# A change to a kernel

A Trainium2 kernel in raw Bass. Each change is traced through the code before it is run; then its result is given, and at the end why.

## The inputs

From the reference program:

~~~python
kernel_name = 'mk_macaron_d1_jaxref_r4_b3d023'
~~~

The reference program's inputs, by name, type and shape:

~~~text
L0_attn_x: float32 [2, 4096, 256]
L0_attn_Wk: float32 [256, 256]
L0_attn_bk: float32 [256]
L0_attn_Wv: float32 [256, 256]
L0_attn_bv: float32 [256]
L0_attn_ln_g: float32 [256]
L0_attn_ln_b: float32 [256]
L0_attn_Wo: float32 [256, 256]
L0_attn_bo: float32 [256]
L0_ffn_W_r: float32 [256, 256]
L0_ffn_W_k: float32 [256, 256]
L0_ffn_W_v: float32 [256, 256]
L0_ffn_mu_r: float32 [256]
L0_ffn_mu_k: float32 [256]
~~~

## The kernel

This version passes the check below. Parts that the changes do not touch are left out, as marked.

~~~python
from contextlib import ExitStack
import concourse.bass as bass
from concourse import mybir
F32 = mybir.dt.float32
F32R = mybir.dt.float32r
BF16 = mybir.dt.bfloat16
I32 = mybir.dt.int32
ALU = mybir.AluOpType
ACT = mybir.ActivationFunctionType
P = 128
LN_EPS = 1e-5
NORM_EPS = 1e-12
STAT = 6
def need(engine, semaphore, count):
    if isinstance(count, int) and count <= 0:
        return
    engine.wait_ge(semaphore, count)
def rounds(engine, n, before, peel, body):
    def has(done, left):
        return lambda b, d: b + d >= -2 * done and b + d < 2 * (left + 1)
# ... lines 21 to 33 left out
    return bass.AP(tensor=first.tensor, offset=first.offset,
                   ap=[list(first.ap[0]), [(c - a) * n, 2], [(b - a) * n, 2], [1, n]])
def at(j, b, d):
    return j + (b + d) // 2, (b + d) % 2
def macaron(nc, x, w_kv, w_o, w_r, w_k, w_v, columns, out):
    B, L, D = x.shape
    FC = D // P
    NT = L // P
    Q = D // 4
    CT = 4
    CW = CT * P
    NJ = NT // CT
    NP = NT // 2
    NS = B * NJ
    MS = B * NP
    assert B == 2 and D == 2 * P and L % CW == 0
    with ExitStack() as ctx:
        def sb(name, shape, dt=F32):
            return ctx.enter_context(nc.sbuf_tensor(name, shape, dt))
        def sem(name):
            return ctx.enter_context(nc.semaphore(name))
        res = sb("res", [P, B * NT * D])
        wkv = sb("wkv", [P, FC, 2 * D])
        wo = sb("wo", [P, FC, D])
        wffn = sb("wffn", [P, 3, FC, D])
        wffn_hi = sb("wffn_hi", [P, 2, FC, D], F32R)
        wffn_lo = sb("wffn_lo", [P, 2, FC, D], F32R)
        cols = sb("cols", [P, 7 * FC])
        lng, lnb = (cols[:, i * FC:(i + 1) * FC] for i in (2, 3))
        cols_less_one = sb("cols_less_one", [P, 2 * FC])
        mur_less_one, muk_less_one = (cols_less_one[:, i * FC:(i + 1) * FC] for i in range(2))
        bias = cols[:, 4 * FC:]
        bias_rest = sb("bias_rest", [P, 3 * FC])
        bias_part = sb("bias_part", [P, 2, 3 * FC], BF16)
        bias_lines = sb("bias_lines", [P, 3 * FC, P])
        bias3 = sb("bias3", [P, 3 * D], BF16)
        ones = sb("ones", [P, P], BF16)
# ... lines 71 to 76 stand in the diff
        minus_half = sb("minus_half", [P, CT])
        minus_one = sb("minus_one", [P, CT])
        eps_tile = sb("eps_tile", [P, CT])
        least = sb("least", [P, 1])
# ... lines 81 to 88 left out
        xn = sb("xn", [P, 2, CT, D])
# ... lines 90 to 99 left out
        gating_buffers = sb("gating_buffers", [P, 2, CT * D])
        gate, gated = (gating_buffers[:, i, :].rearrange("p (t n) -> p t n", n=D) for i in range(2))
        x_st = sb("x_st", [P, CT, STAT])
        x_mv = sb("x_mv", [P, CT, 2])
        x_moments = sb("x_moments", [P, B, NT, 2])
        x_var = sb("x_var", [P, B, NT])
        x_std = sb("x_std", [P, B, NT])
        x_rstd = sb("x_rstd", [P, B, NT])
        x_shift = sb("x_shift", [P, B, NT])
# ... lines 109 to 121 stand in the diff
        kinv = sb("kinv", [P, 2, Q])
        khat = sb("khat", [P, 2, 2, D])
        bprod = xn[:, :, :, :].rearrange("p i t (c n) -> p i (t c) n", n=Q)
        rprod = gating_buffers[:, :, :].rearrange("p i (c n) -> p i c n", n=Q)
        bhalf = sb("bhalf", [P, 2, 2, D])
        rhalf = sb("rhalf", [P, 2, 2, D])
        bound = kact[:, :, :].rearrange("p b (t n) -> p b t n", n=D)
        ret = sb("ret", [P, 2, 2, D])
        normed = sb("normed", [P, 2, D])
        normedT = sb("normedT", [P, FC, 2 * P])
        bank = [ctx.enter_context(nc.psum_tensor(f"bank{i}", [P, 2, 512], F32)) for i in range(4)]
        k_ps, v_ps = bank[1][:, :, :], bank[3][:, :, :]
        transpose_banks, receptance_banks = ([bank[i][:, :, :], bank[2 - i][:, :, :]] for i in (0, 2))
        v_flat = v_ps.rearrange("p h n -> p (h n)")
        v_tok = v_ps.rearrange("p h (t n) -> p (h t) n", n=D)
        t_bank = bank[0][:, 0, :].rearrange("p (f t) -> p f t", f=FC)
        o_bank = bank[0][:, 1, :].rearrange("p (t n) -> p t n", t=2)
        keys = bank[1][:, 0, :].rearrange("p (t n) -> p t n", t=2)
        rt_bank = bank[1][:, 1, :].rearrange("p (f t) -> p f t", f=FC)
        values = [bank[2][:, b, :].rearrange("p (t n) -> p t n", t=2) for b in range(2)]
        memory = [bank[3][:, b, 0:D] for b in range(2)]
        def tiles(tile, n):
            return res[:, bass.ds(tile * D, n * D)].rearrange("p (t n) -> p t n", n=D)
        def rows(dram, b, j, n):
            return dram[b, bass.ds(j * (n * P), n * P), :].rearrange("(t p) n -> p t n", p=P)
        consts_in = sem("consts_in")
        wo_in = sem("wo_in")
        wkv_in = sem("wkv_in")
        consts_pool = sem("consts_pool")
        setup = sem("setup")
        lnb_folded = sem("lnb_folded")
        bias_lines_ready = sem("bias_lines_ready")
# ... lines 154 to 159 stand in the diff
        x_in = [sem(f"x_in{b}") for b in range(2)]
        x_out = [sem(f"x_out{b}") for b in range(2)]
        FFN_SEMS = ["st_done", "stats_done", "var_done", "rstd_done", "shift_done", "xn_done", "T_done", "carry_done", "xnT_done",
# ... lines 163 to 169 stand in the diff
        def for_tiles(name):
            return [sem(f"m_{name}{i}_done") for i in range(2)]
        bprod_done, bhalf_done, bound_done = for_tiles("bprod"), for_tiles("bhalf"), for_tiles("bound")
        rprod_done, rhalf_done, ret_done = for_tiles("rprod"), for_tiles("rhalf"), for_tiles("ret")
        upto_done, after_done = for_tiles("upto"), for_tiles("after")
        def x_ready(engine, stage, b, j):
            if stage == 0:
# ... lines 177 to 185 left out
        def bind_halves(engine, j, b, i):
            s = 2 * j + b
            engine.wait_ge(bprod_done[i], s + 1)
            need(engine, bound_done[i], s)
            p = bprod[:, i, :, :]
            engine.tensor_tensor(quarters(bhalf[:, i, 0, :]), picked(p, BIND_PLUS), picked(p, BIND_MINUS), ALU.subtract)
            engine.tensor_tensor(quarters(bhalf[:, i, 1, :]), picked(p, BIND_REST[0]), picked(p, BIND_REST[1]),
                                 ALU.add).then_inc(bhalf_done[i], 1)
        def bind_total(engine, j, b, i):
            s = 2 * j + b
            engine.wait_ge(bhalf_done[i], s + 1)
            need(engine, after_done[i], s - 1)
            engine.tensor_tensor(bound[:, b, i, :], bhalf[:, i, 0, :], bhalf[:, i, 1, :], ALU.add).then_inc(bound_done[i], 1)
# ... lines 199 to 201 left out
        def ret_halves(engine, j, b, i):
# ... lines 203 to 207 left out
            engine.tensor_tensor(quarters(rhalf[:, i, 1, :]), picked(p, RET_REST[0]), picked(p, RET_REST[1]),
                                 ALU.add).then_inc(rhalf_done[i], 1)
        def ret_total(engine, j, b, i):
# ... lines 211 to 213 left out
            engine.tensor_tensor(ret[:, b, i, :], rhalf[:, i, 0, :], rhalf[:, i, 1, :], ALU.add).then_inc(ret_done[i], 1)
        def key_low(engine, ops, e, j, b):
            s = 2 * j + b
            engine.wait_ge(e["xkhi_done"], s + 1)
            ops.tensor_tensor(xk_lo[:, :, :], xk[:, :, :], xk_hi[:, :, :].bitcast(F32),
                              ALU.subtract).then_inc(e["xklo_done"], 1)
        @block.sync
        def _(sp):
# ... lines 222 to 228 left out
            sp.dma_start(wo[:, :, :], w_o.rearrange("(f p) n -> p f n", p=P)).then_inc(wo_in, 16)
            w_kv_rows = w_kv.rearrange("(f p) n -> p f n", p=P)
            sp.dma_start(wkv[:, :, 0:2 * Q], w_kv_rows[:, :, 0:2 * Q]).then_inc(wkv_in, 16)
            sp.dma_start(wkv[:, :, 2 * Q:3 * Q], w_kv_rows[:, :, 3 * Q:4 * Q]).then_inc(wkv_in, 16)
            sp.dma_start(wkv[:, :, 3 * Q:4 * Q], w_kv_rows[:, :, 2 * Q:3 * Q]).then_inc(wkv_in, 16)
            sp.dma_start(wkv[:, :, D:], w_kv_rows[:, :, D:]).then_inc(wkv_in, 16)
# ... lines 235 to 246 left out
            for h in range(2):
                sp.wait_ge(last_done, h + 1)
                sp.dma_start(rows(out, 1, 2 * NJ - 2 + h, CT // 2),
                             tiles(2 * NT - CT + h * CT // 2, CT // 2)).then_inc(x_out[1], 16)
            sp.wait_ge(x_out[0], 16 * NJ)
            sp.wait_ge(x_out[1], 16 * (NJ + 1))
        @block.vector
        def _(dve):
# ... lines 255 to 260 left out
            def split_weights_high():
                dve.wait_ge(consts_in, 16 * 4)
                nc.vector.tensor_scalar(cols_less_one[:, :], cols[:, 0:2 * FC], -1.0, None, ALU.add)
                nc.vector.tensor_scalar(wffn[:, 2, :, :], wffn[:, 2, :, :], 0.5, None, ALU.mult)
                own(nc.vector.tensor_copy(wffn_hi[:, :, :, :], wffn[:, 0:2, :, :]))
            def split_weights_low(first, end):
                nc.vector.tensor_tensor(wffn_lo[:, first:end, :, :], wffn[:, first:end, :, :],
                                        wffn_hi[:, first:end, :, :].bitcast(F32), ALU.subtract).then_inc(weights_ready, 1)
            def prepare_memory():
                dve.wait_ge(lnb_folded, 1)
                own(nc.vector.tensor_tensor(bias[:, 2 * FC:], v_ps[:, 0, 0:FC], bias[:, 2 * FC:], ALU.add))
                own(nc.vector.tensor_copy(bias_part[:, 0, :], bias))
                nc.vector.tensor_copy(bias_lines[:, :, 0], bias_part[:, 0, :])
                own(nc.vector.tensor_tensor(bias_rest[:, :], bias, bias_part[:, 0, :], ALU.subtract))
                own(nc.vector.tensor_copy(bias_part[:, 1, :], bias_rest[:, :]))
                nc.vector.tensor_copy(bias_lines[:, :, 32], bias_part[:, 1, :])
# ... lines 277 to 284 stand in the diff
                r_tok = receptance_banks[stage].rearrange("p h (t n) -> p (h t) n", n=D)
                def stats(j, b):
                    x_ready(dve, stage, b, j)
                    t = tiles(b * NT + j * CT, CT)
                    for i in range(CT):
                        last = nc.vector.bn_stats(st[:, b, i, :], t[:, i, :])
                    last.then_inc(e["st_done"], 1)
                def aggregate(j, b):
                    for i in range(CT):
                        last = nc.vector.bn_aggr(mv[:, b, i, :], st[:, b, i, :])
                    last.then_inc(e["stats_done"], 1)
                def difference(j, b):
                    s = 2 * j + b
                    dve.wait_ge(e["xnT_done"], s + 1)
                    need(dve, e["xr_done"], FC * s)
                    nc.vector.tensor_tensor(diff[:, :, :], xT_ps, xnT[:, b, :, 0:CW], ALU.subtract).then_inc(e["diff_done"], 1)
                def mix(j, b, f, dst, mu_less_one, read, done):
                    s = 2 * j + b
                    dve.wait_ge(e["diff_done"], s + 1)
                    for semaphore, each in read:
                        need(dve, e[semaphore], each * s)
                    nc.vector.scalar_tensor_tensor(dst[:, f, :], diff[:, f, :], mu_less_one[:, f:f + 1], xT_ps[:, f, :],
                                                   ALU.mult, ALU.add).then_inc(e[done], 1)
                def square(j, b, o):
                    s = 2 * j + b
                    dve.wait_ge(e["relu_done"], 2 * s + o + 1)
                    need(dve, e["v_done"], 2 * s)
                    nc.vector.tensor_tensor(kact[:, o, :], relu_k[:, o, :], k_ps[:, o, :], ALU.mult).then_inc(e["kact_done"], 1)
                def gating(j, b):
# ... lines 314 to 316 left out
                    need(dve, e["res_done"], s)
                    nc.vector.tensor_tensor(gated, v_tok, gate, ALU.mult).then_inc(e["gated_done"], 1)
# ... lines 319 to 322 left out
                def own_wait(s):
                    need(dve, e["shift_done"], s - 1)
                    dve.wait_ge(e["st_done"], s + 1)
# ... lines 326 to 330 left out
                def memory_stats(j, b):
                    s = 2 * j + b
                    dve.wait_ge(e["res_done"], s + 1)
                    t = tiles(b * NT + j * CT, CT)
                    for i in range(CT):
# ... lines 336 to 347 stand in the diff
                    mix_key(0, 0, 1)
                    meanwhile()
                    mix_receptance(0, 0, 0)
                    mix_receptance(0, 0, 1)
                    key_low(dve, nc.vector, e, 0, 0)
                def body(j, has):
                    for b in range(2):
                        nj, nb = at(j, b, 1)
                        mixing = has(b, 1)
                        first = not has(b, -1)
                        if has(b, -1):
                            gating(*at(j, b, -1))
# ... lines 360 to 372 left out
                        if stage == 0 and has(b, -1):
                            memory_stats(*at(j, b, -1))
                def steps():
# ... lines 376 to 378 left out
                def last_blocks():
                    dve.wait_ge(e["gate_done"], NS)
                    dve.wait_ge(e["res_done"], NS - 1)
                    for h in range(2):
                        span = slice(h * CT // 2, (h + 1) * CT // 2)
                        dve.wait_ge(e["v_done"], 2 * (NS - 1) + h + 1)
                        nc.vector.tensor_tensor(gated[:, span, :], v_tok[:, span, :], gate[:, span, :],
                                                ALU.mult).then_inc(e["gated_done"], 1)
                        dve.wait_ge(e["gated_done"], NS + h)
                        t = tiles(2 * NT - CT + h * CT // 2, CT // 2)
                        nc.vector.tensor_tensor(t, t, gated[:, span, :], ALU.add).then_inc(last_done, 1)
                return stats_of, memory_stats, first_mix, steps, last_gating, last_blocks
            def mem():
                def x_variance(n, first, end):
                    dve.wait_ge(m["x_moments_done"], 2 * (end // CT))
                    nc.vector.tensor_scalar(x_var[:, :, first:end], x_moments[:, :, first:end, 1], LN_EPS, None,
                                            ALU.add).then_inc(m["x_var_done"], 1)
                def x_scales(n, first, end):
                    dve.wait_ge(m["x_std_done"], n + 1)
                    nc.vector.reciprocal(x_rstd[:, :, first:end], x_std[:, :, first:end]).then_inc(m["x_rstd_done"], 1)
                    dve.wait_ge(m["x_rstd_done"], n + 1)
                    nc.vector.tensor_scalar(x_gain[:, :, first:end], x_rstd[:, :, first:end], 1.0, None, ALU.add)
                    nc.vector.scalar_tensor_tensor(x_shift[:, :, first:end], x_moments[:, :, first:end, 0], -1.0,
                                                   x_rstd[:, :, first:end], ALU.mult, ALU.mult).then_inc(m["x_scales_done"], 1)
                def ln_stats(j, b):
                    s = 2 * j + b
                    need(dve, m["normed_done"], s - 1)
                    for i in range(2):
                        dve.wait_ge(ret_done[i], s + 1)
                        nc.vector.bn_stats(n_st[:, b, i, :], ret[:, b, i, :]).then_inc(m["st_done"], 1)
                def ln_moments(j, b):
                    s = 2 * j + b
# ... lines 411 to 427 stand in the diff
                def key_sum(j, b):
# ... lines 429 to 436 stand in the diff
                    need(dve, m["khat_done"], s)
                    nc.vector.reciprocal(kinv[:, :, :], knorm[:, :, :]).then_inc(m["kinv_done"], 1)
                def key_unit(j, b):
                    s = 2 * j + b
                    dve.wait_ge(m["kinv_done"], s + 1)
                    dve.wait_ge(m["ksq_done"], s + 1)
                    need(dve, rprod_done[1], s - 1)
                    nc.vector.tensor_tensor(khat[:, b, :, :].rearrange("p t (c n) -> p t c n", n=Q),
                                            keys.rearrange("p t (c n) -> p t c n", n=Q),
                                            kinv[:, :, :].unsqueeze(2).to_broadcast([P, 2, 4, Q]), ALU.mult).then_inc(m["khat_done"], 1)
                def all_products(dst, b, i, of, done):
                    nc.vector.tensor_tensor(
                        dst[:, i, :, :].rearrange("p (a b) n -> p a b n", a=4),
                        of.rearrange("p (a n) -> p a n", n=Q).unsqueeze(2).to_broadcast([P, 4, 4, Q]),
                        khat[:, b, i, :].rearrange("p (b n) -> p b n", n=Q).unsqueeze(1).to_broadcast([P, 4, 4, Q]),
                        ALU.mult).then_inc(done, 1)
                def bind(j, b, i):
# ... lines 454 to 456 left out
                    need(dve, bound_done[i], s)
                    all_products(bprod, b, i, values[b][:, i, :], bprod_done[i])
                def retrieve(j, b, i):
                    s = 2 * j + b
                    need(dve, ret_done[i], s)
# ... lines 462 to 472 left out
                def store_x(j, b):
# ... lines 474 to 477 left out
                    nc.vector.tensor_tensor(t, o_bank, t, ALU.add).then_inc(m["x_done"], 1)
                def body(j, has, start_last):
                    for b in range(2):
                        behind = has(b, -1)
                        if not has(b, 1):
                            start_last()
                        if has(b, 1):
                            key_unit(*at(j, b, 1))
                            bind(*at(j, b, 1), 0)
                        retrieve(j, b, 0)
                        if behind:
                            ln_stats(*at(j, b, -1))
                        if has(b, 1):
                            bind(*at(j, b, 1), 1)
                        if behind:
                            own_stats(*at(j, b, -1))
# ... lines 494 to 508 stand in the diff
                    rounds(dve, NP, 2, 2, lambda j, has: body(j, has, start_last))
                def last_layernorm():
                    store_x(NP - 2, 1)
# ... lines 512 to 520 stand in the diff
                return x_variance, x_scales, first_bind, steps, last_layernorm, last_store
            stats_of, memory_stats, first_mix, ffn_steps, last_gating, _ = ffn(0)
            x_variance, x_scales, first_bind, mem_steps, last_layernorm, last_store = mem()
            nc.vector.memset(ones[:, :], 1.0)
            stats_of(0, 0)
            split_weights_high()
            split_weights_low(0, 1)
            stats_of(0, 1)
# ... lines 529 to 534 stand in the diff
            x_scales(0, 0, NT - CT)
            memory_stats(NJ - 1, 1)
            x_variance(1, NT - CT, NT)
            first_bind()
            x_scales(1, NT - CT, NT)
            stats_of, _, first_mix, ffn_steps, _, last_blocks = ffn(1)
# ... lines 541 to 547 left out
            ffn_steps()
            last_blocks()
        @block.scalar
        def _(act):
            tables = 0
            def load_table(function):
                nonlocal tables
                need(act, table_loaded, tables)
                nc.scalar.activation(spare_act[:, :], eps_tile[:, 0:1], function).then_inc(table_loaded, 1)
                tables += 1
            def ffn(stage):
                e = ffn_sems[stage]
                xT_ps = transpose_banks[stage]
                r_tok = receptance_banks[stage].rearrange("p h (t n) -> p (h t) n", n=D)
                def evict_xT(j, b, first):
                    s = 2 * j + b
                    act.wait_ge(e["T_done"], s + 1)
                    need(act, e["diff_done"], s - 1)
                    if not first:
                        nc.scalar.copy(xnT[:, b, :, 0:1], xnT[:, b, :, CW:CW + 1]).then_inc(e["carry_done"], 1)
                        act.wait_ge(e["carry_done"], s - 1)
                    nc.scalar.copy(xnT[:, b, :, 1:CW + 1], xT_ps).then_inc(e["xnT_done"], 1)
                def normalize(j, b):
                    s = 2 * j + b
                    act.wait_ge(e["shift_done"], s + 1)
                    need(act, e["T_done"], s - 1)
                    t = tiles(b * NT + j * CT, CT)
                    for i in range(CT):
                        last = nc.scalar.activation(xn[:, b, i, :], t[:, i, :], ACT.Identity, bias=shift[:, b, i:i + 1],
                                                    scale=rstd[:, b, i:i + 1])
                    last.then_inc(e["xn_done"], 1)
                def key_high(j, b):
                    s = 2 * j + b
                    act.wait_ge(e["xk_done"], FC * (s + 1))
                    need(act, e["k_done"], 2 * s)
                    nc.scalar.copy(xk_hi[:, :, :], xk[:, :, :]).then_inc(e["xkhi_done"], 1)
                def receptance_high(j, b):
                    s = 2 * j + b
                    act.wait_ge(e["xr_done"], FC * (s + 1))
                    need(act, e["r_done"], s)
                    nc.scalar.copy(xr_hi[:, :, :], xr[:, :, :]).then_inc(e["xrhi_done"], 1)
                def relu(j, b, o):
                    s = 2 * j + b
# ... lines 591 to 596 stand in the diff
                    need(act, e["gated_done"], s)
                    nc.scalar.activation(gate, r_tok, ACT.Sigmoid).then_inc(e["gate_done"], 1)
                def first_block(before_key, after_key):
                    evict_xT(0, 0, True)
                    normalize(0, 1)
# ... lines 602 to 606 left out
                    if stage == 1:
                        load_table(ACT.Sigmoid)
                def body(j, has):
                    for b in range(2):
# ... lines 611 to 616 stand in the diff
                            normalize(1, 0)
                        if has(b, 1):
                            key_high(*at(j, b, 1))
                            receptance_high(*at(j, b, 1))
                        sigmoid(j, b)
                        if has(b, 2):
# ... lines 623 to 636 stand in the diff
                    t = tiles(b * NT + j * 2, 2)
                    for i in range(2):
                        last = nc.scalar.activation(m_xn[:, i, :], t[:, i, :], ACT.Identity, bias=x_shift[:, b, bass.ds(j * 2 + i, 1)],
                                                    scale=x_rstd[:, b, bass.ds(j * 2 + i, 1)])
                    last.then_inc(m["xn_done"], 1)
                def add_normalized(j, b):
                    t = tiles(b * NT + j * 2, 2)
                    for i in range(2):
                        last = nc.scalar.activation(t[:, i, :], t[:, i, :], ACT.Identity, bias=x_shift[:, b, bass.ds(j * 2 + i, 1)],
                                                    scale=x_gain[:, b, bass.ds(j * 2 + i, 1)])
                    last.then_inc(m["res_done"], 1)
                def evict_xT(j, b):
                    s = 2 * j + b
                    act.wait_ge(m["T_done"], s + 1)
                    need(act, m["V_done"], s)
                    nc.scalar.copy(m_xnT[:, :, :], t_bank).then_inc(m["xnT_done"], 1)
                def key_square(j, b):
# ... lines 654 to 660 stand in the diff
                    nc.scalar.activation(above[:, :, :], ksum[:, :, :], ACT.Relu, bias=minus_least[:, :]).then_inc(m["above_done"], 1)
                    act.wait_ge(m["above_done"], s + 1)
                    need(act, m["kinv_done"], s)
# ... lines 664 to 674 stand in the diff
                    act.wait_ge(m["nT_done"], s + 1)
# ... lines 676 to 681 stand in the diff
                    normalize(0, 0)
                    evict_xT(0, 0)
                    add_normalized(0, 0)
                    normalize(0, 1)
                    key_square(0, 0)
                    evict_xT(0, 1)
                    key_norm(0, 0)
                    add_normalized(0, 1)
# ... lines 690 to 695 stand in the diff
                    for b in range(2):
                        ahead, behind = has(b, 2), has(b, -2)
                        if behind:
                            ret_normalize(j - 1, b)
                        if ahead:
                            evict_xT(j + 1, b)
                        if behind:
# ... lines 703 to 706 left out
                        if has(b, -1):
                            std(*at(j, b, -1))
                        if ahead:
                            key_norm(j + 1, b)
                        if has(b, 3):
                            normalize(*at(j, b, 3))
                def steps():
                    rounds(act, NP, 2, 2, body)
                def last_but_one():
                    evict_nT(NP - 1, 0)
                def last_layernorm():
                    std(NP - 1, 1)
                    ret_normalize(NP - 1, 1)
                    evict_nT(NP - 1, 1)
# ... lines 721 to 727 stand in the diff
            act.wait_ge(bias_rows_ready, 1)
            nc.scalar.copy(bias3[:, 0:2 * Q], v_flat[:, 0:2 * Q])
            nc.scalar.copy(bias3[:, 2 * Q:3 * Q], v_flat[:, 3 * Q:4 * Q])
            nc.scalar.copy(bias3[:, 3 * Q:4 * Q], v_flat[:, 2 * Q:3 * Q])
            nc.scalar.copy(bias3[:, D:], v_flat[:, D:3 * D]).then_inc(bias_rows_ready, 1)
# ... lines 733 to 739 stand in the diff
            first_block(last_but_one, last_layernorm)
            ffn_steps()
        @block.gpsimd
        def _(pool):
            def prepare():
# ... lines 745 to 750 stand in the diff
                nc.gpsimd.memset(minus_half[:, :], -0.5)
                nc.gpsimd.memset(minus_one[:, :], -1.0)
                nc.gpsimd.memset(eps_tile[:, :], LN_EPS)
                nc.gpsimd.memset(least[:, :], NORM_EPS ** 2)
                nc.gpsimd.memset(minus_least[:, :], -NORM_EPS ** 2)
                nc.gpsimd.iota(pos[:, :], pattern=[[P, NT]], base=1, channel_multiplier=1).then_inc(consts_pool, 1)
# ... lines 757 to 764 left out
            def ffn(stage):
                e = ffn_sems[stage]
                xT_ps = transpose_banks[stage]
                r_tok = receptance_banks[stage].rearrange("p h (t n) -> p (h t) n", n=D)
                def inverse_std(j, b):
                    s = 2 * j + b
                    pool.wait_ge(e["stats_done"], s + 1)
                    need(pool, e["xn_done"], s - 1)
                    nc.gpsimd.tensor_tensor(minus_mean[:, b, :], mv[:, b, :, 0], minus_one[:, :], ALU.mult)
                    nc.gpsimd.tensor_tensor(rstd[:, b, :], mv[:, b, :, 1], eps_tile[:, :], ALU.add).then_inc(e["var_done"], 1)
                    pool.wait_ge(e["var_done"], s + 1)
                    nc.gpsimd.tensor_tensor(rstd[:, b, :], rstd[:, b, :], minus_half[:, :], ALU.pow).then_inc(e["rstd_done"], 1)
                    pool.wait_ge(e["rstd_done"], s + 1)
                    nc.gpsimd.tensor_tensor(shift[:, b, :], minus_mean[:, b, :], rstd[:, b, :], ALU.mult).then_inc(e["shift_done"], 1)
                def receptance_low(j, b):
                    s = 2 * j + b
                    pool.wait_ge(e["xrhi_done"], s + 1)
                    nc.gpsimd.tensor_tensor(xr_lo[:, :, :], xr[:, :, :], xr_hi[:, :, :].bitcast(F32),
                                            ALU.subtract).then_inc(e["xrlo_done"], 1)
                def residual(j, b):
                    s = 2 * j + b
                    pool.wait_ge(e["gated_done"], s + 1)
                    t = tiles(b * NT + j * CT, CT)
                    nc.gpsimd.tensor_tensor(t, t, gated, ALU.add).then_inc(e["res_done"], 1)
                def first_block():
                    receptance_low(0, 0)
                    inverse_std(1, 0)
                def body(j, has):
                    for b in range(2):
                        if has(b, 3):
                            inverse_std(*at(j, b, 3))
                        if has(b, -1):
                            residual(*at(j, b, -1))
                        if has(b, 1):
                            key_low(pool, nc.gpsimd, e, *at(j, b, 1))
                            receptance_low(*at(j, b, 1))
                def steps():
                    rounds(pool, NJ, 1, 2, body)
                    if stage == 0:
                        residual(NJ - 1, 1)
                return inverse_std, first_block, steps
            def mem():
# ... lines 807 to 810 left out
                def body(j, has):
                    for b in range(2):
                        if has(b, -1):
                            ret_sum(nc.gpsimd, *at(j, b, -1), 1)
                        if has(b, 1):
                            bind_sum(nc.gpsimd, *at(j, b, 1), 0)
                        ret_sum(nc.gpsimd, j, b, 0)
                        if has(b, 1):
                            bind_sum(nc.gpsimd, *at(j, b, 1), 1)
                rounds(pool, NP, 2, 2, body)
            inverse_std, first_block, ffn_steps = ffn(0)
            inverse_std(0, 0)
            inverse_std(0, 1)
            first_block()
            ffn_steps()
            mem()
            inverse_std, first_block, ffn_steps = ffn(1)
            inverse_std(0, 0)
            inverse_std(0, 1)
            ret_sum(nc.gpsimd, NP - 1, 1, 1)
            first_block()
            ffn_steps()
        @block.tensor
        def _(pe):
            def fold_bias():
                pe.wait_ge(consts_in, 16 * 4)
                pe.wait_ge(wo_in, 16)
                for o in range(FC):
                    for f in range(FC):
                        last = nc.tensor.matmul(v_ps[:, 0, o:o + 1], wo[:, f, o * P:(o + 1) * P], lnb[:, f:f + 1],
# ... lines 841 to 846 stand in the diff
                last.then_inc(bias_rows_ready, 1)
            def parts(out_ap, high, low, f_high, f_low):
                n = 3 * FC
                k = 0
                for f in range(FC):
                    for w, v in ((high, f_high), (low, f_high), (high, f_low)):
                        last = nc.tensor.matmul(out_ap, w(f), v(f), start=k == 0, stop=k == n - 1)
                        k += 1
                return last
            def ffn(stage):
                e = ffn_sems[stage]
                xT_ps = transpose_banks[stage]
                r_tok = receptance_banks[stage].rearrange("p h (t n) -> p (h t) n", n=D)
                def transposes(j, b):
                    s = 2 * j + b
                    pe.wait_ge(e["xn_done"], s + 1)
                    need(pe, e["xnT_done"], s)
                    need(pe, e["xr_done"], FC * s)
                    for f in range(FC):
                        for i in range(CT):
                            last = nc.tensor.transpose(xT_ps[:, f, i * P:(i + 1) * P], xn[:, b, i, f * P:(f + 1) * P], ident[:, :])
                    last.then_inc(e["T_done"], 1)
                def key(j, b):
                    s = 2 * j + b
                    pe.wait_ge(e["xklo_done"], s + 1)
                    need(pe, e["kact_done"], 2 * s)
# ... lines 873 to 876 left out
                def by_token(dst, x, w, first=0, end=CT):
                    for i in range(first, end):
                        for f in range(FC):
                            last = nc.tensor.matmul(dst[:, i, :], x[:, f, i * P:(i + 1) * P], wffn[:, w, f, :],
                                                    start=f == 0, stop=f == FC - 1)
                    return last
                def receptance(j, b):
                    s = 2 * j + b
                    pe.wait_ge(e["xrlo_done"], s + 1)
                    need(pe, e["gate_done"], s)
                    for i in range(CT):
                        last = parts(r_tok[:, i, :],
                                     lambda f: xr_hi[:, f, i * P:(i + 1) * P], lambda f: xr_lo[:, f, i * P:(i + 1) * P],
                                     lambda f: wffn_hi[:, 1, f, :], lambda f: wffn_lo[:, 1, f, :])
                    last.then_inc(e["r_done"], 1)
                def value(j, b):
                    s = 2 * j + b
                    pe.wait_ge(e["kact_done"], 2 * s + 2)
                    need(pe, e["gated_done"], s)
                    by_token(v_tok, kact, 2, 0, CT // 2).then_inc(e["v_done"], 1)
                    by_token(v_tok, kact, 2, CT // 2, CT).then_inc(e["v_done"], 1)
                def body(j, has):
                    for b in range(2):
                        first = not has(b, -1)
                        key(j, b)
                        if stage == 0 and first:
                            pe.wait_ge(weights_ready, 2)
                        if stage == 1 and first:
                            pe.wait_ge(m["x_done"], MS)
# ... lines 906 to 911 stand in the diff
                def steps():
                    rounds(pe, NJ, 1, 2, body)
                return transposes, steps
            def mem(ffn_transposes):
                def transposes(j, b):
                    s = 2 * j + b
                    pe.wait_ge(m["xn_done"], s + 1)
                    need(pe, m["xnT_done"], s)
                    for f in range(FC):
                        for i in range(2):
                            last = nc.tensor.transpose(t_bank[:, f, i * P:(i + 1) * P], m_xn[:, i, f * P:(f + 1) * P], ident[:, :])
                    last.then_inc(m["T_done"], 1)
                def project(dst, col, done):
                    for i in range(2):
                        for f in range(FC):
                            nc.tensor.matmul(dst[:, i, :], m_xnT[:, f, i * P:(i + 1) * P], wkv[:, f, col:col + D],
                                             start=f == 0, stop=False)
                        last = nc.tensor.matmul(dst[:, i, :], ones[:, :], bias3[:, col:col + D], start=False, stop=True)
                    last.then_inc(done, 1)
                def project_keys(j, b):
                    s = 2 * j + b
                    pe.wait_ge(m["xnT_done"], s + 1)
                    need(pe, m["khat_done"], s)
                    project(keys, 0, m["K_done"])
                def project_values(j, b):
                    s = 2 * j + b
                    need(pe, bprod_done[1], s - 1)
                    project(values[b], D, m["V_done"])
# ... lines 940 to 949 left out
                def ret_transposes(j, b):
                    s = 2 * j + b
                    pe.wait_ge(m["normed_done"], s + 1)
                    need(pe, m["normedT_done"], s)
                    for f in range(FC):
                        for i in range(2):
                            last = nc.tensor.transpose(rt_bank[:, f, i * P:(i + 1) * P], normed[:, i, f * P:(f + 1) * P], ident[:, :])
                    last.then_inc(m["nT_done"], 1)
                def output(j, b):
                    s = 2 * j + b
                    pe.wait_ge(m["normedT_done"], s + 1)
                    need(pe, m["x_done"], s)
                    for i in range(2):
                        for f in range(FC):
                            nc.tensor.matmul(o_bank[:, i, :], normedT[:, f, i * P:(i + 1) * P], wo[:, f, :],
                                             start=f == 0, stop=False)
# ... lines 966 to 972 stand in the diff
                    project_keys(0, b)
                    if b == 0:
                        pe.wait_ge(ffn_sems[0]["gate_done"], NS)
                    project_values(0, b)
# ... lines 977 to 979 left out
                def body(j, has):
                    for b in range(2):
                        sum_upto(j, b, 0)
                        if has(b, -1):
                            sum_after(*at(j, b, -1), 1)
# ... lines 985 to 998 left out
                rounds(pe, NP, 2, 2, body)
# ... lines 1000 to 1004 left out
            transposes, ffn_steps = ffn(0)
# ... lines 1006 to 1012 left out
            transposes, ffn_steps = ffn(1)
# ... lines 1014 to 1043 left out
~~~

## The check

Each version is built for the chip and then run in the instruction-level simulator with its race detector on. The run must end, and the outputs must be finite and agree with the reference within bounds. A version can fail by a data race, a semaphore race, a deadlock, NaN or inf, wrong values, a read of memory that it has not written, or a refusal by the build. The simulator fills memory that was never written with NaN and refuses most reads of bytes that still belong to an earlier tile.

## Change 1, to the kernel above

~~~diff
--- before.py
+++ after.py
@@ -71,6 +71,7 @@
         ident = sb("ident", [P, P])
         upto = sb("upto", [P, P])
         after = sb("after", [P, P])
+        mean_of = sb("mean_of", [P, P])
         zeros = sb("zeros", [P, D])
         pos = sb("pos", [P, NT], I32)
         eps_pos = sb("eps_pos", [P, NT])
@@ -109,13 +110,11 @@
         x_gain = sb("x_gain", [P, B, NT])
         n_st = sb("n_st", [P, 2, 2, STAT])
         n_mv = sb("n_mv", [P, 2, 2, 2])
-        n_var = sb("n_var", [P, 2, 2])
         n_std = sb("n_std", [P, 2, 2])
         n_rstd = sb("n_rstd", [P, 2, 2])
-        n_shift = sb("n_shift", [P, 2, 2])
         m_xn = sb("m_xn", [P, 2, D])
         m_xnT = sb("m_xnT", [P, FC, 2 * P])
-        ksq = sb("ksq", [P, 2, D])
+        ksq = sb("ksq", [P, 2, Q, 4])
         ksum = sb("ksum", [P, 2, Q])
         above = sb("above", [P, 2, Q])
         knorm = sb("knorm", [P, 2, Q])
@@ -154,6 +153,7 @@
         bias_rows_ready = sem("bias_rows_ready")
         weights_ready = sem("weights_ready")
         mem_ready = sem("mem_ready")
+        wo_scaled = sem("wo_scaled")
         shift_zeroed = sem("shift_zeroed")
         table_loaded = sem("table_loaded")
         last_done = sem("last_done")
@@ -163,7 +163,7 @@
                     "diff_done", "xk_done", "xkhi_done", "xklo_done", "xr_done", "xrhi_done", "xrlo_done", "k_done",
                     "relu_done", "kact_done", "r_done", "gate_done", "v_done", "gated_done", "res_done"]
         ffn_sems = [{n: sem(f"f{i}_{n}") for n in FFN_SEMS} for i in range(2)]
-        MEM_SEMS = ["x_st_done", "x_mv_done", "x_moments_done", "x_var_done", "x_std_done", "x_rstd_done", "x_scales_done", "st_done", "mv_done", "var_done", "std_done", "rstd_done", "scales_done", "xn_done", "T_done", "xnT_done",
+        MEM_SEMS = ["x_st_done", "x_mv_done", "x_moments_done", "x_var_done", "x_std_done", "x_rstd_done", "x_scales_done", "st_done", "mv_done", "std_done", "rstd_done", "xn_done", "T_done", "xnT_done",
                     "res_done", "K_done", "V_done", "ksq_done", "ksum_done", "above_done", "knorm_done",
                     "kinv_done", "khat_done", "normed_done", "nT_done", "normedT_done", "O_done", "x_done"]
         m = {n: sem(f"m_{n}") for n in MEM_SEMS}
@@ -277,8 +277,12 @@
                 nc.vector.tensor_tensor(bias_lines[:, :, 64], bias_rest[:, :], bias_part[:, 1, :],
                                         ALU.subtract).then_inc(bias_lines_ready, 1)
                 for f in range(FC):
-                    nc.vector.tensor_scalar(wo[:, f, :], wo[:, f, :], lng[:, f:f + 1], None, ALU.mult)
-                nc.vector.tensor_scalar(eps_pos[:, :], pos[:, :], LN_EPS, None, ALU.mult).then_inc(mem_ready, 1)
+                    nc.vector.tensor_scalar(wo[:, f, :], wo[:, f, :], lng[:, f:f + 1], None, ALU.mult).then_inc(wo_scaled, 1)
+                nc.vector.tensor_scalar(eps_pos[:, :], pos[:, :], LN_EPS, None, ALU.mult)
+            def centre_output_weights():
+                dve.wait_ge(bias_rows_ready, 2)
+                for f in range(FC):
+                    nc.vector.tensor_tensor(wo[:, f, :], wo[:, f, :], v_flat[:, 3 * D:4 * D], ALU.subtract).then_inc(mem_ready, 1)
             def ffn(stage):
                 e = ffn_sems[stage]
                 xT_ps = transpose_banks[stage]
@@ -336,12 +340,11 @@
                         last = nc.vector.bn_stats(x_st[:, i, :], t[:, i, :])
                     last.then_inc(m["x_st_done"], 1)
                     dve.wait_ge(m["x_st_done"], s + 1)
+                    need(dve, m["x_moments_done"], s)
                     nc.vector.memset(spare[:, :], 0.0)
                     for i in range(CT):
                         last = nc.vector.bn_aggr(x_mv[:, i, :], x_st[:, i, :])
                     last.then_inc(m["x_mv_done"], 1)
-                    dve.wait_ge(m["x_mv_done"], s + 1)
-                    nc.vector.tensor_copy(x_moments[:, b, bass.ds(j * CT, CT), :], x_mv[:, :, :]).then_inc(m["x_moments_done"], 1)
                 def first_mix(meanwhile):
                     difference(0, 0)
                     mix_key(0, 0, 0)
@@ -411,17 +414,9 @@
                     for i in range(2):
                         last = nc.vector.bn_aggr(n_mv[:, b, i, :], n_st[:, b, i, :])
                     last.then_inc(m["mv_done"], 1)
-                def ln_variance(j, b):
-                    dve.wait_ge(m["mv_done"], 2 * j + b + 1)
-                    nc.vector.tensor_tensor(n_var[:, b, :], n_mv[:, b, :, 1], eps_pos[:, bass.ds(j * 2, 2)],
-                                            ALU.add).then_inc(m["var_done"], 1)
                 def ln_inverse(j, b):
                     dve.wait_ge(m["std_done"], 2 * j + b + 1)
                     nc.vector.reciprocal(n_rstd[:, b, :], n_std[:, b, :]).then_inc(m["rstd_done"], 1)
-                def ln_scales(j, b):
-                    dve.wait_ge(m["rstd_done"], 2 * j + b + 1)
-                    nc.vector.scalar_tensor_tensor(n_shift[:, b, :], n_mv[:, b, :, 0], -1.0, n_rstd[:, b, :],
-                                                   ALU.mult, ALU.mult).then_inc(m["scales_done"], 1)
                 def own_stats(j, b):
                     dve.wait_ge(m["st_done"], 2 * (2 * j + b) + 2)
                     nc.vector.memset(spare[:, :], 0.0)
@@ -429,8 +424,7 @@
                     s = 2 * j + b
                     dve.wait_ge(m["ksq_done"], s + 1)
                     need(dve, m["above_done"], s)
-                    nc.vector.tensor_reduce(ksum[:, :, :], ksq[:, :, :].rearrange("p t (c n) -> p t n c", n=Q),
-                                            mybir.AxisListType.X, ALU.add).then_inc(m["ksum_done"], 1)
+                    nc.vector.tensor_reduce(ksum[:, :, :], ksq[:, :, :, :], mybir.AxisListType.X, ALU.add).then_inc(m["ksum_done"], 1)
                 def key_inverse(j, b):
                     s = 2 * j + b
                     dve.wait_ge(m["knorm_done"], s + 1)
@@ -494,15 +488,11 @@
                             ln_moments(*at(j, b, -1))
                         if has(b, 2):
                             key_sum(j + 1, b)
-                        if behind:
-                            ln_variance(*at(j, b, -1))
                         if has(b, -3):
                             store_x(*at(j, b, -3))
                         if behind:
                             ln_inverse(*at(j, b, -1))
                         retrieve(j, b, 1)
-                        if behind:
-                            ln_scales(*at(j, b, -1))
                         if has(b, 2):
                             key_inverse(j + 1, b)
                 def steps(start_last):
@@ -512,9 +502,7 @@
                     ln_stats(NP - 1, 1)
                     own_stats(NP - 1, 1)
                     ln_moments(NP - 1, 1)
-                    ln_variance(NP - 1, 1)
                     ln_inverse(NP - 1, 1)
-                    ln_scales(NP - 1, 1)
                     store_x(NP - 1, 0)
                 def last_store():
                     store_x(NP - 1, 1)
@@ -529,6 +517,7 @@
             first_mix(prepare_memory)
             split_weights_low(1, 2)
             stats_of(1, 0)
+            centre_output_weights()
             ffn_steps()
             x_variance(0, 0, NT - CT)
             last_gating()
@@ -591,6 +580,10 @@
                     act.wait_ge(e["k_done"], 2 * s + o + 1)
                     need(act, e["kact_done"], 2 * s)
                     nc.scalar.activation(relu_k[:, o, :], k_ps[:, o, :], ACT.Relu).then_inc(e["relu_done"], 1)
+                def keep_moments(j, b):
+                    s = 2 * j + b
+                    act.wait_ge(m["x_mv_done"], s + 1)
+                    nc.scalar.copy(x_moments[:, b, bass.ds(j * CT, CT), :], x_mv[:, :, :]).then_inc(m["x_moments_done"], 1)
                 def sigmoid(j, b):
                     s = 2 * j + b
                     act.wait_ge(e["r_done"], s + 1)
@@ -611,6 +604,8 @@
                         first = not has(b, -1)
                         if has(b, 2) and not first:
                             normalize(j + 1, b)
+                        if stage == 0 and has(b, -2):
+                            keep_moments(j - 1, b)
                         relu(j, b, 0)
                         relu(j, b, 1)
                         if first:
@@ -623,14 +618,17 @@
                             evict_xT(j + 1, b, False)
                 def steps():
                     rounds(act, NJ, 1, 2, body)
-                return normalize, first_block, steps
+                return normalize, keep_moments, first_block, steps
             def mem():
                 def x_std_of(n, first, end):
                     act.wait_ge(m["x_var_done"], n + 1)
                     nc.scalar.activation(x_std[:, :, first:end], x_var[:, :, first:end], ACT.Sqrt).then_inc(m["x_std_done"], 1)
                 def std(j, b):
-                    act.wait_ge(m["var_done"], 2 * j + b + 1)
-                    nc.scalar.activation(n_std[:, b, :], n_var[:, b, :], ACT.Sqrt).then_inc(m["std_done"], 1)
+                    act.wait_ge(m["mv_done"], 2 * j + b + 1)
+                    for i in range(2):
+                        last = nc.scalar.activation(n_std[:, b, i:i + 1], n_mv[:, b, i, 1:2], ACT.Sqrt,
+                                                    bias=eps_pos[:, bass.ds(j * 2 + i, 1)])
+                    last.then_inc(m["std_done"], 1)
                 def normalize(j, b):
                     s = 2 * j + b
                     need(act, m["T_done"], s)
@@ -654,7 +652,8 @@
                     s = 2 * j + b
                     act.wait_ge(m["K_done"], s + 1)
                     need(act, m["ksum_done"], s)
-                    nc.scalar.activation(ksq[:, :, :], keys, ACT.Square).then_inc(m["ksq_done"], 1)
+                    nc.scalar.activation(ksq[:, :, :, :].rearrange("p t n c -> p t c n"), keys.rearrange("p t (c n) -> p t c n", n=Q),
+                                         ACT.Square).then_inc(m["ksq_done"], 1)
                 def key_norm(j, b):
                     s = 2 * j + b
                     act.wait_ge(m["ksum_done"], s + 1)
@@ -664,11 +663,10 @@
                     nc.scalar.activation(knorm[:, :, :], above[:, :, :], ACT.Sqrt, bias=least[:, :]).then_inc(m["knorm_done"], 1)
                 def ret_normalize(j, b):
                     s = 2 * j + b
-                    act.wait_ge(m["scales_done"], s + 1)
+                    act.wait_ge(m["rstd_done"], s + 1)
                     need(act, m["nT_done"], s)
                     for i in range(2):
-                        last = nc.scalar.activation(normed[:, i, :], ret[:, b, i, :], ACT.Identity, bias=n_shift[:, b, i:i + 1],
-                                                    scale=n_rstd[:, b, i:i + 1])
+                        last = nc.scalar.activation(normed[:, i, :], ret[:, b, i, :], ACT.Identity, scale=n_rstd[:, b, i:i + 1])
                     last.then_inc(m["normed_done"], 1)
                 def evict_nT(j, b):
                     s = 2 * j + b
@@ -676,6 +674,7 @@
                     need(act, m["O_done"], s)
                     nc.scalar.copy(normedT[:, :, :], rt_bank).then_inc(m["normedT_done"], 1)
                 def first_keys():
+                    keep_moments(NJ - 1, 0)
                     load_table(ACT.Sqrt)
                     x_std_of(0, 0, NT - CT)
                     act.wait_ge(m["x_scales_done"], 1)
@@ -690,6 +689,7 @@
                     key_square(0, 1)
                     key_norm(0, 1)
                     normalize(1, 0)
+                    keep_moments(NJ - 1, 1)
                     x_std_of(1, NT - CT, NT)
                     act.wait_ge(m["x_scales_done"], 2)
                 def body(j, has):
@@ -721,7 +721,7 @@
                 return first_keys, ret_normalize, steps, last_but_one, last_layernorm
             act.wait_ge(consts_pool, POOL_CONSTS)
             load_table(ACT.Sigmoid)
-            normalize, first_block, ffn_steps = ffn(0)
+            normalize, keep_moments, first_block, ffn_steps = ffn(0)
             first_keys, ret_normalize, mem_steps, last_but_one, last_layernorm = mem()
             normalize(0, 0)
             first_block(lambda: None, lambda: None)
@@ -733,7 +733,7 @@
             ffn_steps()
             first_keys()
             mem_steps()
-            normalize, first_block, ffn_steps = ffn(1)
+            normalize, _, first_block, ffn_steps = ffn(1)
             normalize(0, 0)
             ret_normalize(NP - 1, 0)
             act.wait_ge(shift_zeroed, 1)
@@ -745,6 +745,7 @@
                 nc.gpsimd.memset(ident[:, :], 0.0)
                 nc.gpsimd.memset(upto[:, :], 1.0)
                 nc.gpsimd.memset(after[:, :], 1.0)
+                nc.gpsimd.memset(mean_of[:, :], 1.0 / D)
                 nc.gpsimd.memset(zeros[:, :], 0.0)
                 nc.gpsimd.memset(bias_lines[:, :, :], 0.0)
                 nc.gpsimd.memset(xnT[:, :, :, 0:1], 0.0)
@@ -841,6 +842,9 @@
                                                 start=f == 0, stop=f == FC - 1)
                 last.then_inc(lnb_folded, 1)
             def bias_rows():
+                pe.wait_ge(wo_scaled, FC)
+                for f in range(FC):
+                    nc.tensor.matmul(v_flat[:, 3 * D:4 * D], mean_of[:, :], wo[:, f, :], start=f == 0, stop=f == FC - 1)
                 pe.wait_ge(bias_lines_ready, 1)
                 for c in range(3 * FC):
                     last = nc.tensor.transpose(v_flat[:, c * P:(c + 1) * P], bias_lines[:, c, :], ident[:, :])
@@ -906,6 +910,7 @@
                         receptance(j, b)
                         if stage == 0 and first:
                             pe.wait_ge(bias_rows_ready, 2)
+                            pe.wait_ge(mem_ready, FC)
                         value(j, b)
                         if has(b, 2):
                             transposes(j + 1, b)
@@ -966,7 +971,7 @@
                         last = nc.tensor.matmul(o_bank[:, i, :], ones[:, :], bias3[:, 2 * D:], start=False, stop=True)
                     last.then_inc(m["O_done"], 1)
                 pe.wait_ge(wkv_in, 16 * 4)
-                pe.wait_ge(mem_ready, 1)
+                pe.wait_ge(mem_ready, FC)
                 pe.wait_ge(ffn_sems[0]["kact_done"], FC * NS)
                 for b in range(2):
                     transposes(0, b)
~~~

### Trace

1. The hunks in order.
   - `mean_of` [128,128] is added.
   - `n_var` and `n_shift` go. `ksq` becomes [P,2,Q,4].
   - Semaphore `wo_scaled` is added; `var_done` and `scales_done` go.
   - `prepare_memory`: each `wo` scaling increments `wo_scaled`. The `eps_pos` write loses its increment. `centre_output_weights` subtracts `v_flat[:, 3D:4D]` from `wo` and increments `mem_ready` FC times.
   - `memory_stats`: gains `need(x_moments_done, s)` and loses the Vector copy into `x_moments`.
   - `ln_variance` and `ln_scales` and their calls go. `key_sum` reduces `ksq` directly.
   - Vector calls `centre_output_weights` after `stats_of(1, 0)`.
   - Scalar gains `keep_moments`, called in the stage 0 body and twice in `first_keys`. `std` reads `n_mv` with `eps_pos` as bias. `key_square` writes a permuted `ksq`. `ret_normalize` drops its bias and waits `rstd_done`.
   - GpSimd fills `mean_of`.
   - PE: `bias_rows` gains the mean matmuls, and the `mem_ready` waits become FC.

2. Space. `mean_of` adds 512 bytes per partition; `n_var` and `n_shift` give back 32. `ksq` keeps 2·64·4 = 512 elements. Growth is small, and the total cannot be formed from the printed lines.

3. Who writes `mean_of` before PE reads it? The GpSimd memset stands before the `iota(...).then_inc(consts_pool, 1)`. PE reads it after `pe.wait_ge(wo_scaled, FC)`. PE's own wait on `consts_pool` is in left-out lines. It already reads `ident`, filled one memset earlier in the same function, so the place is plausible but not shown.

4. Is `wo` ordered? FC = 2. Vector scales f=0 and f=1, `wo_scaled` reaches 2, and PE accumulates ones/D times `wo` into columns 768..1023 of `v_flat`. These lie in the second 2 KiB bank of `bank[3]`. Transposes c=4 and c=5 then write columns 512..767 of that bank. Per the Trainium skill's PSUM page, a later `first_mm` clears bits and not data. The mean group is already complete, so its values stay. Vector meanwhile reads `v_ps[:, 0, 0:FC]`, in the other bank. The transposes into that one follow `bias_lines_ready`.

5. Can `centre_output_weights` read too early or clash with Scalar? It waits `bias_rows_ready` 2. The second increment is on Scalar's last bias copy, which itself followed the PE increment on the last transpose. PE matmuls complete in order, so its `wo` reads and the mean are done. PE's `value(0,0)` overwrites the bank only after `pe.wait_ge(mem_ready, FC)`. Both subtractions increment, so the count reaches 2. Vector blocks there before `ffn_steps`, but `weights_ready` 2 and the first `key_low` are already issued. No PE step needed for the bias rows depends on the later Vector steps in the printed lines.

6. Is the arithmetic sound? Output is rstd·(ret − mean)·W. Subtracting from W its column mean over the D rows gives rstd·ret·(W − mean W), the same number. The sqrt takes variance plus `eps_pos`, as `ln_variance` did. The permuted `ksq` holds element (t,n,c), and reducing X sums c, as before.

7. The new layernorm waits. `std` waits `mv_done` 2j+b+1, then `ln_inverse` waits `std_done`, then `ret_normalize` waits `rstd_done`. `n_rstd[:, b]` is rewritten two slots later, after `ln_stats` has needed `normed_done` ≥ s−1, which covers slot s−2. `eps_pos` is written by Vector long before the `mv_done` increment that Scalar waits for. The deleted semaphores have no waiter left in the printed lines.

8. `x_moments` in the stage 0 loop. At slot s Scalar runs `keep_moments` for s−2, waiting `x_mv_done` ≥ s−1. Vector's `memory_stats` for s−2 ran at the end of slot s−1. Vector at the end of slot s runs `memory_stats` for s−1, needing `x_moments_done` ≥ s−1, which `keep_moments` for s−2 supplies. First trip: s=1 runs `memory_stats(0,0)` with need 0, and s=2 keeps it. Last trip: s=NS−1 keeps NS−3, count NS−2. No cycle forms inside the loop.

9. After the loop, Vector. `x_variance(0, 0, NT-CT)` waits 2·(NJ−1) = NS−2, which is met. `x_scales(0, ...)` waits `x_std_done` 1. Scalar's `first_keys` starts with `keep_moments(NJ-1, 0)`, bringing the count to NS−1, then `x_std_of(0, ...)`. Vector's `memory_stats(NJ - 1, 1)` needs NS−1, met. It computes `x_mv` and `x_mv_done` reaches NS.

10. The next Vector call is `x_variance(1, NT - CT, NT)`. Its line is `dve.wait_ge(m["x_moments_done"], 2 * (end // CT))`, which is 2·NJ = NS. The NS-th increment can only be `keep_moments(NJ-1, 1)`: the loop gives NS−2 and `first_keys` gives two. Where does Scalar issue it? After `normalize(1, 0)`, near the end of `first_keys`.

11. What must Scalar pass before that? In order: normalize(0,0), evict_xT(0,0), add_normalized(0,0), normalize(0,1), key_square(0,0), evict_xT(0,1), then `key_norm(0, 0)`. That one holds `act.wait_ge(m["ksum_done"], s + 1)`, with s=0, so value 1. `ksum_done` is incremented only by Vector's `key_sum`. `key_sum` belongs to the Vector `mem()` functions, run from `first_bind()` or the steps. In Vector's program `first_bind()` comes right after `x_variance(1, NT - CT, NT)`. The body of `first_bind` is left out, but every possible place for `key_sum(0, 0)` lies after this wait.

12. The cycle is therefore closed. Vector stands at `x_moments_done` ≥ NS with the value at NS−1. Scalar stands at `ksum_done` ≥ 1 with the value 0. Each queue is in order, so neither can skip ahead. Before the change Vector itself copied the moments in `memory_stats(NJ - 1, 1)`, so the count NS came from its own queue.

13. Weighing. Steps 3 to 8 show no race or wrong value met earlier, apart from the unseen `consts_pool` wait on PE. The wait pair of step 12 does not depend on timing, since it follows from program order on two engines. The forecast is that the run will stop in the transition from stage 0 to the memory part, with Vector and Scalar waiting on each other.

Verdict before the run: it deadlocks (chance of passing: 3 in 100).

### Result

The version deadlocked.

~~~text
DeadlockException: Deadlock detected!
simulate(): machine quiescent with 55 timeline(s) still parked — deadlock:
  core 0 I-1985: parked on SemWait { wait: SyncWait { sync_type: semaphore, id: 184, ant_name: Some("m_ksum_done"), wait_mode: sem_ge_imm, wait_value: Some(1), wait_reg: None }, receive_overhead_ns: 8 }
  core 0 I-2834: parked on SemWait { wait: SyncWait { sync_type: semaphore, id: 194, ant_name: Some("m_bprod0_done"), wait_mode: sem_ge_imm, wait_value: Some(1), wait_reg: None }, receive_overhead_ns: 35 }
[cut]
~~~

## Trying a fix

Steps 10 to 12 found this fault: the message's `m_ksum_done` at 1 is Scalar's wait in `key_norm(0, 0)`, and `m_bprod0_done` at 1 is a follower. The message is cut. A repair must issue the last `keep_moments` before that wait.

~~~diff
--- before.py
+++ after.py
@@ -685,4 +685,5 @@
                     key_square(0, 0)
                     evict_xT(0, 1)
+                    keep_moments(NJ - 1, 1)
                     key_norm(0, 0)
                     add_normalized(0, 1)
@@ -690,5 +691,4 @@
                     key_norm(0, 1)
                     normalize(1, 0)
-                    keep_moments(NJ - 1, 1)
                     x_std_of(1, NT - CT, NT)
                     act.wait_ge(m["x_scales_done"], 2)
~~~

Scalar now waits for `x_mv_done` at NS, which Vector reaches after `x_scales(0, ...)` without needing any key sum. The copy brings `x_moments_done` to NS, so Vector can enter `first_bind()` and raise `ksum_done`. The counts are unchanged, and the copied columns are disjoint from those that `x_scales(0, ...)` reads. The remaining risk is a fault in the memory rounds or the output arithmetic that the deadlock hid; steps 6 and 7 speak against it. Chance of passing: 88 in 100.

The patched version passed the check.

The run confirms the placement; the patched version was not run on a chip. The patch cures the fault and gives up no overlap: `key_norm(0, 0)` already needed a key sum that Vector issues only after `memory_stats(NJ - 1, 1)`, so the earlier wait for `x_mv_done` holds back nothing that could have gone on. That `key_sum(0, 0)` stands in `first_bind()` rests on left-out lines. The "must" of the try is too strict: had the last copy stayed in Vector's own queue, as in the old kernel, this cycle would not have formed either.

## Why change 1 failed

The deciding rule comes from the code: each engine keeps its program order, so an increment that another engine needs before it can go on must stand ahead of every wait that depends on that engine's later work. The old kernel was safe because Vector did the `x_moments` copy itself in `memory_stats`. On a chip the same waits could never be met, so the failing version would hang (not run).

The trace in hindsight. The forecast was right, by the true cause; steps 10 to 12 decided it, and their counts hold on recount. Step 1 is false in "the `mem_ready` waits become FC": one existing wait goes from 1 to FC, and the one before `value` is new. Step 3 is false in that `ident` is "filled one memset earlier": the memsets of `upto` and `after` stand between it and `mean_of`, so it is three earlier. Step 4 is false in that Vector "meanwhile" reads `v_ps[:, 0, 0:FC]`: that read stands in Vector's program ahead of the `wo` scalings that the mean matmuls wait for. None of these slips touches the verdict. Step 3 left PE's wait on `consts_pool` to left-out lines. Step 11 rested on the position of `first_bind()`, since its body is left out, and step 8 assumed how `rounds` walks the slots. The patched version changes only the call's place, so its pass closes the simulator's side of the doubts in steps 3 to 8. No second fault showed.

To carry over. When a copy that raises a counter moves from one engine to another, find every wait for that counter. For each, check that the new engine issues the increments that the wait needs before any of its own waits that depend on work behind that wait.
